# A change to a kernel

A Trainium2 kernel in raw Bass. Each change is traced through the code before it is run; then its result is given, and at the end why.

## The inputs

From the reference program:

~~~python
kernel_name = 'mk_macaron_d4_jaxref_r8_8adc66'
~~~

The reference program's inputs, by name, type and shape:

~~~text
L0_attn_x: float32 [4, 512, 128]
L0_attn_w_qkv: float32 [384, 128]
L0_attn_w_out: float32 [128, 128]
L0_attn_rel_emb: float32 [129, 8]
L0_ffn_input_patterns: float32 [1024, 128]
L0_ffn_process_input_weights: float32 [512, 1024]
L0_ffn_process_values: float32 [512, 64]
L0_ffn_output_input_weights: float32 [1024, 64]
L0_ffn_output_patterns: float32 [1024, 128]
L1_attn_Wq: float32 [128, 128]
L1_attn_Wk: float32 [128, 128]
L1_attn_Wv: float32 [128, 128]
L1_attn_Wo: float32 [128, 128]
L1_attn_Wb: float32 [128, 16]
L1_attn_bb: float32 [16]
L1_ffn_in_proj_w: float32 [384, 128]
L1_ffn_in_proj_b: float32 [384]
L1_ffn_out_proj_w: float32 [128, 128]
L1_ffn_out_proj_b: float32 [128]
L1_ffn_gate_w: float32 [8, 128]
L1_ffn_gate_b: float32 [8]
L1_ffn_expert_w: float32 [8, 128, 128]
L1_ffn_expert_b: float32 [8, 128]
L1_ffn_ln1_w: float32 [128]
L1_ffn_ln1_b: float32 [128]
L1_ffn_ln2_w: float32 [128]
L1_ffn_ln2_b: float32 [128]
L2_attn_Wqkv: float32 [384, 128]
L2_attn_Wout: float32 [128, 128]
L2_ffn_router_w: float32 [128, 8]
L2_ffn_router_b: float32 [8]
L2_ffn_w1: float32 [8, 128, 1024]
L2_ffn_b1: float32 [8, 1024]
L2_ffn_w2: float32 [8, 512, 128]
L2_ffn_b2: float32 [8, 128]
L3_attn_Wq: float32 [128, 128]
L3_attn_bq: float32 [128]
L3_attn_Wk: float32 [128, 128]
L3_attn_bk: float32 [128]
L3_attn_Wv: float32 [128, 128]
L3_attn_bv: float32 [128]
L3_attn_Wo: float32 [128, 128]
L3_attn_bo: float32 [128]
L3_ffn_wqkv: float32 [2, 128, 1536]
L3_ffn_q_scale: float32 [2, 64]
L3_ffn_k_scale: float32 [2, 64]
L3_ffn_wo: float32 [2, 512, 128]
L3_ffn_ln_g: float32 [2, 128]
L3_ffn_ln_b: float32 [2, 128]
L3_ffn_w1: float32 [2, 128, 682]
L3_ffn_b1: float32 [2, 682]
L3_ffn_w2: float32 [2, 341, 128]
L3_ffn_b2: float32 [2, 128]
~~~

## The kernel

This version passes the check below. Parts that the changes do not touch are left out, as marked.

~~~python
from contextlib import ExitStack, contextmanager
import numpy as np
import concourse.bass as bass
from concourse import mybir
F32 = mybir.dt.float32
BF16 = mybir.dt.bfloat16
ALU = mybir.AluOpType
ACT = mybir.ActivationFunctionType
AX = mybir.AxisListType
P = 128
B, L, D = 4, 512, 128
NT = L // P
H, HD = 16, 8
NI, NP_, DV = 1024, 512, 64
KI, KP = NI // 8, NP_ // 8
NE = 8
HID2 = 512
NC2 = HID2 // P
DEPTH, LH, LHD, WIN = 2, 8, 64, 64
# ... lines 20 to 22 left out
REL = 32
MAX_REL = 64
RW = 256
NEG = -1e30
EPS = 1e-5
VW = 168
# ... lines 29 to 31 left out
SCRATCH = 4096
LEVELS = [
# ... lines 34 to 40 stand in the diff
    [("l2f_rw", NE), ("l2a_qkv", 3 * D), ("l2a_out", D)],
    [("l3a_qkv", 3 * D), ("l3a_out", D), ("l3f_qkv", DEPTH * 3 * INNER), ("l3f_wo", DEPTH * 4 * D),
# ... lines 43 to 49 stand in the diff
        [("l3a_qkv_b", 3 * D), ("l3a_out_b", D), ("l3f_b2", DEPTH * D)]]
ROW_COLS = NE * D
def offsets(fields):
    at, out = 0, {}
# ... lines 54 to 65 left out
class Notes:
    def __init__(self, nc):
        self.nc, self.made = nc, []
    def __call__(self, name):
        self.made.append(self.nc.alloc_semaphore(f"{name}_{self.nc.next_id()}"))
# ... lines 71 to 73 left out
        self.at, self.w, self.n, self.parts = m.ps[:, bank, :], w, 0, []
        self.atb = m.psb[:, bank, :]
        self.spare = False
        self.note, self.filled, self.taken = notes, notes("filled"), notes("taken")
# ... lines 78 to 80 left out
    def add(self, span, **engines):
        self.parts.append((span, engines))
def program(parts, name, eng):
    total = sum(span for span, _ in parts)
    begun = 0.0
    for span, engines in parts:
        if name in engines:
# ... lines 88 to 93 stand in the diff
        steps = program(parts, name, eng)
        t = next(steps, None)
        if t is not None:
            live.append([t, i, steps])
    while live:
        first = min(live, key=lambda s: (s[0], s[1]))
        t = next(first[2], None)
        if t is None:
# ... lines 102 to 124 stand in the diff
    p, at, n = m.row_at[name]
    b = n if b is None else b
    return nc.tensor.matmul(out, m.onesb[p:p + 3, :], m.rowparts[p:p + 3, at + a:at + b], start=False, stop=True, **kw)
def bank(m, i, n=512):
    return m.ps[:, i, 0:n]
# ... lines 130 to 133 left out
def normalize(nc, m, lane, src, dst, ready=None, gain=None, shift=None, out_T=None, col_gain=None, col_shift=None):
# ... lines 135 to 137 left out
    def vector(dve):
# ... lines 139 to 142 left out
        for t in range(NT):
            nc.vector.bn_stats(w.st6[:, t, :], src[:, t, :]).then_inc(norm_step, 1)
# ... lines 145 to 175 left out
    def tensor(pe):
        yield 4.5 if gain is None else 7.0
        if f > 0:
            pe.wait_ge(lane.taken, f)
        for t in range(NT):
            pe.wait_ge(norm_ready, NT if gain is not None else t + 1)
            ins = nc.tensor.transpose(lane.at[:, t * P:(t + 1) * P], dst[:, t, :], m.weight["ident"])
        ins.then_inc(lane.filled, 1)
    def scalar(act):
        yield 6.0 if gain is None else 8.5
        act.wait_ge(lane.filled, f + 1)
        if col_gain is None:
            nc.scalar.copy(out_T, lane.at).then_inc(lane.taken, 1)
        else:
            nc.scalar.activation(out_T, lane.at, ACT.Identity, bias=col_shift, scale=col_gain).then_inc(lane.taken, 1)
    span = (7.0 if gain is None else 10.0) if out_T is not None else (5.0 if gain is None else 7.0)
    if out_T is None:
        lane.add(span, vector=vector, gpsimd=gpsimd)
    else:
        lane.add(span, vector=vector, gpsimd=gpsimd, tensor=tensor, scalar=scalar)
# ... lines 196 to 198 left out
    def tensor(pe):
        yield 0.0
        pe.wait_ge(*ready)
        if f > 0:
            pe.wait_ge(lane.taken, f)
        for t in range(NT):
            ins = nc.tensor.transpose(lane.at[:, t * P:(t + 1) * P], src[:, t, :], m.weight["ident"])
        ins.then_inc(lane.filled, 1)
    def scalar(act):
        yield 1.5
        act.wait_ge(lane.filled, f + 1)
        nc.scalar.copy(out_T, lane.at).then_inc(lane.taken, 1)
    lane.add(2.5, tensor=tensor, scalar=scalar)
# ... lines 212 to 224 left out
    def scalar(act):
        for t in range(NT):
            yield 2.0 * t + 1.0
            act.wait_ge(lane.filled, f + t + 1)
            nc.scalar.activation(q_dst[:, t, :], lane.at[:, 0:D], ACT.Copy, scale=q_scale)
            nc.scalar.copy(k_dst[:, t, :], lane.at[:, D:2 * D])
            nc.scalar.copy(v_heads(V)[:, t, :, 0:HD],
                           lane.at[:, 2 * D:3 * D].rearrange("p (h e) -> p h e", h=H)).then_inc(lane.taken, 1)
# ... lines 233 to 240 left out
    part1, split1, part2, split2, stacked = (lane.note(n) for n in ("part1", "split1", "part2", "split2", "stacked"))
# ... lines 242 to 265 left out
    def scalar(act):
        for i, (s, at) in enumerate(((0, 3), (0, 5), (1, 2))):
            yield 1.7 + 0.8 * i
            if i == 0:
                act.wait_ge(part1, 2)
            ins = nc.scalar.copy(block(s, at), block(s, 0))
        ins.then_inc(stacked, 1)
# ... lines 273 to 285 left out
    lane.add(7.5, vector=vector, scalar=scalar, gpsimd=gpsimd)
# ... lines 287 to 289 left out
def score_rows(a, h):
    return a.QX[:, q_slot(h), :], a.KX[:, h // 2, :]
def copy_q(copy, a, pair, src):
    for e in range(2):
        ins = copy(a.QX[64 * e:64 * e + 64, q_slot(2 * pair + e), :], src[64 * e:64 * e + 64, :])
# ... lines 295 to 302 left out
    lane.add(0.1, gpsimd=gpsimd)
    return cleared, 1
def turn_stacks(nc, m, lane, a, stkk, ready, cleared=None):
# ... lines 306 to 324 left out
    def scalar(act):
        for pair in range(0, 8, 2):
            yield 2.0 * pair + 0.8
            take(act, nc.scalar.copy, pair)
    def vector(dve):
        for pair in range(1, 8, 2):
            yield 2.0 * pair + 0.8
            take(dve, nc.vector.tensor_copy, pair)
    lane.add(17.0, tensor=tensor, scalar=scalar, vector=vector)
    return lane.taken, f + 8
def rope_heads(nc, m, lane, x, o, tmp, groups, interleaved, ready):
    products, turned = lane.note("products"), lane.note("roped")
# ... lines 337 to 361 left out
    def tensor(pe):
        for t in range(NT):
            yield 1.0 * t
            if t == 0 and f > 0:
                pe.wait_ge(lane.taken, f)
            for c in range(4):
                ins = nc.tensor.matmul(lane.at[:, t * P:(t + 1) * P], otok[:, c, t * P:(t + 1) * P],
                                       weight[:, c * D:(c + 1) * D], start=(c == 0), stop=(c == 3))
        ins.then_inc(lane.filled, 1)
    def vector(dve):
        yield 4.0
        dve.wait_ge(lane.filled, f + 1)
        x2 = x.rearrange("p t d -> p (t d)")
        nc.vector.tensor_tensor(x2, lane.at, x2, ALU.add).then_inc(lane.taken, 1)
    lane.add(5.0, tensor=tensor, vector=vector)
# ... lines 377 to 379 left out
    inverted = lane.note("inverted")
    def tensor(pe):
        for t in range(NT):
            yield 2.0 * t
            if f + t > 0:
                pe.wait_ge(lane.taken, f + t)
            for g in range(4):
                ins = nc.tensor.transpose(lane.at[:, g * P:(g + 1) * P], otok[:, g, t * P:(t + 1) * P], m.weight["ident"])
            ins.then_inc(lane.filled, 1)
# ... lines 389 to 398 left out
    lane.add(8.5, tensor=tensor, vector=vector)
# ... lines 400 to 408 left out
            ins = nc.tensor.transpose(lane.at[:, t * P:(t + 1) * P], ot[:, t, :], m.weight["ident"])
# ... lines 410 to 418 left out
    def scalar(act):
        yield 1.0
        act.wait_ge(lane.filled, f + 1)
        nc.scalar.copy(oT, lane.at).then_inc(lane.taken, 1)
    def vector(dve):
        yield 4.0
        dve.wait_ge(lane.filled, f + 2)
        nc.vector.tensor_tensor(dst.rearrange("p t d -> p (t d)"), lane.at, add.rearrange("p t d -> p (t d)"),
                                ALU.add).then_inc(lane.taken, 1)
    lane.add(5.0, tensor=tensor, scalar=scalar, vector=vector)
# ... lines 429 to 432 left out
    shifted, exped, gate_step, chosen = lane.note("shifted"), lane.note("exped"), lane.note("gate_step"), lane.note("chosen")
# ... lines 434 to 436 left out
    def tensor(pe):
        yield 0.0
        pe.wait_ge(lane.taken, f)
        for t in range(NT):
            nc.tensor.matmul(lg[:, t, :], src_T[:, t * P:(t + 1) * P], weight, start=True, stop=False)
            ins = add_row(nc, m, lg[:, t, :], row)
        ins.then_inc(lane.filled, 1)
    def scalar(act):
        yield 2.5
        act.wait_ge(lane.taken, f + 1)
        nc.scalar.activation(w.gp[:, :, :], w.gl[:, :, :], ACT.Exp).then_inc(exped, 1)
# ... lines 448 to 465 left out
        other, own = w.gl[:, :, :].unsqueeze(2).to_broadcast(wide), w.gl[:, :, :].unsqueeze(3).to_broadcast(wide)
# ... lines 467 to 486 left out
    lane.add(7.5, tensor=tensor, scalar=scalar, vector=vector)
# ... lines 488 to 490 left out
        ins = nc.tensor.transpose(out[:, i * P:(i + 1) * P], vals[:, c:c + 1].to_broadcast([P, P]), m.weight["ident"])
# ... lines 492 to 494 left out
        self.nc, self.m, self.w, self.vals, self.row, self.chunks, self.out = nc, m, w, vals, row, chunks, out
# ... lines 496 to 520 left out
CI, CP = NI // P, NP_ // P
def l0_ffn_pre(nc, m, lane, a, b, l):
    s, w = m.pre, m.rank_pre
    normalize(nc, m, lane, m.x[b], s.h, out_T=s.hT)
    banks = (lane.at, bank(m, 5)) if lane.spare else (lane.at,)
    N = len(banks)
    f = lane.fills(CI + 3)
    at = [banks[(f + i) % N] for i in range(CI + 3)]
    ranks = Ranks(nc, m, lane.note, w, w.acc, w.row, CI, at[CI + 2])
    T = 1.6 if N == 2 else 2.4
# ... lines 531 to 536 left out
                nc.tensor.matmul(at[i], m.weight["ip_T"][:, i * P:(i + 1) * P], s.hT, start=True,
                                 stop=True).then_inc(lane.filled, 1)
# ... lines 539 to 545 left out
    def scalar(act):
        for i in range(CI + 2):
            yield T * i + 1.0 + (1.0 if i >= CI else 0.0)
            act.wait_ge(lane.filled, f + i + 1)
            if i < CI:
                if i >= 2:
                    act.wait_ge(lane.taken, f + i - 1)
                nc.scalar.activation(w.row[:, (i % 2) * L:(i % 2 + 1) * L], at[i], ACT.Gelu,
                                     accum_out=w.acc[:, i:i + 1]).then_inc(lane.taken, 1)
            else:
                nc.scalar.copy(w.row[:, (i - CI) * L:(i - CI + 1) * L], at[i]).then_inc(lane.taken, 1)
    def vector(dve):
        for c in range(CI):
            yield R + 1.3 * c
            if c == 0:
                dve.wait_ge(lane.taken, f + CI + 2)
            ranks.compare(dve, c)
        yield R + 1.3 * CI + 1.0
        ranks.pick(dve, KI, w.acc, a.wv).then_inc(lane.taken, 1)
    lane.add(R + 1.3 * CI + 2.0, tensor=tensor, scalar=scalar, vector=vector)
def l0_ffn_core(nc, m, note, a, b, l):
    c, w = m.l0f, m.rank_core
    row_in, row, columns, shifted, exped, proc, agg_in, agg, outs_in = (note(n) for n in (
        "row_in", "row", "columns", "shifted", "exped", "proc", "agg_in", "agg", "outs_in"))
    piw_in, oiw_in = note("piw_in"), note("oiw_in")
    op_in = note("op_in")
    piw = c.piw.rearrange("p (c n) -> p c n", c=CI)
    pv = m.weight["pv"].rearrange("p (c n) -> p c n", c=CP)
    ranks = Ranks(nc, m, note, w, w.acc, w.row, CP, bank(m, 3))
    def sync(sp):
        yield 0.0
        if b == 0:
            sp.dma_start(c.piw, m.stream[:, 0:8 * NP_]).then_inc(piw_in, 16)
            sp.dma_start(c.oiw, m.stream[:, 8 * NP_:8 * NP_ + NI]).then_inc(oiw_in, 16)
            sp.dma_start(c.op, m.stream[:, 8 * NP_ + NI:8 * NP_ + 2 * NI]).then_inc(op_in, 16)
# ... lines 581 to 590 stand in the diff
        for i in range(CP):
            yield 16.2 + i
# ... lines 593 to 610 left out
    def scalar(act):
        yield 10.7
        act.wait_ge(row_in, 1)
        nc.scalar.activation(w.row, bank(m, 0), ACT.Gelu, scale=1.0 / L).then_inc(row, 1)
# ... lines 615 to 617 left out
        nc.scalar.activation(w.ex, w.acc, ACT.Exp, bias=m.nm[:, 0:1]).then_inc(exped, 1)
# ... lines 619 to 621 left out
    def vector(dve):
        yield 11.5
        dve.wait_ge(row, 1)
        for i in range(CP):
            nc.vector.scalar_tensor_tensor(out=c.diag[:, i % 2, :], in0=w.row[:, i * P:(i + 1) * P], scalar=1.0,
                                           in1=m.weight["ident"], op0=ALU.mult, op1=ALU.mult,
                                           accum_out=w.acc[:, i:i + 1]).then_inc(columns, 1)
# ... lines 629 to 645 left out
def l0_ffn_post(nc, m, lane, a, b, l):
# ... lines 647 to 667 left out
    def scalar(act):
        for i in range(2):
            yield 3.0 * i + 1.7
            act.wait_ge(lane.filled, f + i + 1)
            nc.scalar.copy(w.row[:, i * L:(i + 1) * L], lane.at).then_inc(lane.taken, 1)
    def vector(dve):
# ... lines 674 to 682 left out
        nc.vector.scalar_tensor_tensor(out=m.x[b], in0=lane.at[:, 0:D].unsqueeze(1).to_broadcast([P, NT, D]), scalar=0.5,
                                       in1=m.x[b], op0=ALU.mult, op1=ALU.add).then_inc(lane.taken, 1)
    lane.add(26.0, tensor=tensor, scalar=scalar, vector=vector)
FULL, CAUSAL, BLOCK32 = range(3)
def attend8(nc, m, note, a, kind):
# ... lines 688 to 691 left out
    elif kind == CAUSAL:
        first = [([qt], (qt + 1) * P) for qt in range(NT)]
        second = [([kt], kt * P) for kt in range(NT)]
    else:
# ... lines 696 to 702 stand in the diff
    total = GROUPS * N2
    prob8 = m.core[:, 0:PROBS * L].rearrange("p (s n) -> p s n", s=PROBS)
# ... lines 705 to 718 left out
    scores, negmax, max_split, ring_in, ring_out, av, o_out, pstep = (note(n) for n in (
# ... lines 720 to 722 left out
    def tensor(pe):
        def score(i):
            h, (qts, nk) = first_unit(i)
            q, k = score_rows(a, h)
            if i >= NS:
                pe.wait_ge(negmax, i - NS + 1)
# ... lines 729 to 736 left out
            if kind == CAUSAL:
                ins = nc.tensor.matmul(b[:, nk - P:nk], m.identb, m.negcausal, start=False, stop=True,
                                       skip_group_check=True)
# ... lines 740 to 803 left out
    def vector(dve):
        for i in range(GROUPS * N1):
            yield i + 0.5
            h, (qts, nk) = first_unit(i)
            dve.wait_ge(scores, i + 1)
            src = m.ps[:, SCORES[i % NS], 0:len(qts) * nk]
            if len(qts) > 1:
                src = src.rearrange("p (a b) -> p a b", a=len(qts))
            nc.vector.tensor_reduce(nm_of(h, qts), src, AX.X, ALU.max, negate=True).then_inc(negmax, 1)
# ... lines 813 to 828 left out
    def scalar(act):
        def take_q(g, n):
            at = turn_at(g, n)
            act.wait_ge(ring_in, at + 1)
            copy_q(nc.scalar.copy, a, 2 * g + n, m.psb[:, RING[at % NR], 0:L]).then_inc(ring_out, 1)
        def give_out(g):
            act.wait_ge(av, len(second) * (g + 1))
            nc.scalar.copy(a.otok[:, g, :], m.ps[:, OUT, :]).then_inc(o_out, 1)
# ... lines 837 to 839 left out
        for i in range(total):
# ... lines 841 to 848 left out
            if i >= PROBS and i % 4 == 0:
                act.wait_ge(av, i // 4 - 1)
            nc.scalar.activation(prob8[:, i % PROBS, 0:L - q0], m.ps[:, RING[at % NR], 0:L - q0],
                                 ACT.Exp).then_inc(ring_out, 1)
            if i >= N2 + 3 and (i - 3) % N2 == 0:
                give_out((i - 3) // N2 - 1)
        yield LEAD + total + 0.5
# ... lines 856 to 962 stand in the diff
    raw = s.raw.rearrange("p t (s n) -> p t s n", s=2)
# ... lines 964 to 972 stand in the diff
            yield 3.0 * r
            pe.wait_ge(lane.taken, f + r)
            for i in range(4):
                for qt in range(NT):
# ... lines 977 to 981 left out
    def scalar(act):
        for r in range(4):
# ... lines 984 to 990 stand in the diff
            if r == 0 and b < 2:
                sp.wait_ge(m.shear_set[a.p], 16 * m.shear_parts)
            sp.wait_ge(lane.taken, f + r + 1)
            base = RW + r * n * P * RW
            dst = shear[base:base + n * P * RW].rearrange("(h i w) -> i h w", h=n, w=RW)[:, :, 0:REL]
# ... lines 996 to 1010 stand in the diff
    norm_ready = normalize(nc, m, lane, m.x[b], y)
    tmp = [s.tmp[:, i, 0:NT * H * 4].rearrange("p (t h e) -> p t h e", t=NT, e=4) for i in range(4)]
    roped = rope_heads(nc, m, lane, heads8(y), heads8(s.h), tmp, H, True, (norm_ready, NT))
# ... lines 1014 to 1019 left out
    stacked = stack_parts(nc, m, lane, s.raw_heads, a.stkq, s.stkk, s.res, ready)
# ... lines 1021 to 1023 left out
def l1_ffn_post(nc, m, lane, a, b, l):
    s = m.post
    y = m.y[b]
    divided = divide(nc, m, lane, a.otok, s.ot)
    added = out_project(nc, m, lane, s.ot, s.oT, m.weight["l1f_out"], "l1f_out_b", y, y, divided)
# ... lines 1029 to 1033 left out
    def tensor(pe):
        for u in range(2 * NT):
            yield 2.7 * u
            t, e0 = divmod(u, 2)
            pe.wait_ge(lane.taken, f + u)
            nc.tensor.matmul(lane.at, s.hT[:, t * P:(t + 1) * P], m.weight["l1f_exp"][:, e0 * HW:(e0 + 1) * HW],
                             start=True, stop=False)
            add_row(nc, m, lane.at, "l1f_exp_b", e0 * HW, (e0 + 1) * HW).then_inc(lane.filled, 1)
# ... lines 1042 to 1071 left out
    lane.add(1.0, vector=vector2)
def l1_attn_pre(nc, m, lane, a, b, l):
    s = m.pre
    normalize(nc, m, lane, m.x[b], s.h, out_T=s.hT)
# ... lines 1076 to 1079 left out
    def tensor(pe):
        for t in range(NT):
            yield 2.5 * t
            pe.wait_ge(lane.taken, f + t)
            nc.tensor.matmul(lane.at[:, 0:3 * D + H], s.hT[:, t * P:(t + 1) * P], m.weight["l1a_qkvb"], start=True, stop=True)
            add_row(nc, m, lane.at[:, 3 * D:3 * D + H], "l1a_bb", skip_group_check=True).then_inc(lane.filled, 1)
# ... lines 1086 to 1101 left out
        nc.gpsimd.tensor_tensor(m.ss[:, 1, :], m.ss[:, 0, :], m.weight["half"], ALU.pow).then_inc(rooted, 1)
# ... lines 1103 to 1119 left out
    lane.add(36.0, tensor=tensor, scalar=scalar, gpsimd=gpsimd, vector=vector)
    stacked = stack_parts(nc, m, lane, s.raw_heads, a.stkq, s.stkk, s.res, (normed, 1))
    turned = turn_stacks(nc, m, lane, a, s.stkk, stacked)
# ... lines 1123 to 1127 left out
    lane.add(2.0, gpsimd=keep_k)
def l1_attn_core(nc, m, note, a, b, l):
    states, state_ready, zeroed, scores, masked, av, o_out = (note(n) for n in (
        "states", "state_ready", "zeroed", "scores", "masked", "av", "o_out"))
    units = [(g, t) for g in range(4) for t in range(NT)]
    U = len(units)
    order = [0, 2, 1, 3]
    state = m.core[:, 0:(NT - 1) * 4 * P].rearrange("p (t n) -> p t n", n=4 * P)
    prob = m.core[:, 2048:2048 + 2 * L].rearrange("p (s n) -> p s n", s=2)
# ... lines 1137 to 1195 left out
    def scalar(act):
        for g in range(4):
            yield NT * (g + 1) + 1.5
            act.wait_ge(av, NT * (g + 1))
            nc.scalar.copy(a.otok[:, g, :], bank(m, 4 + g % 2)).then_inc(o_out, 1)
# ... lines 1201 to 1205 left out
    normalize(nc, m, lane, m.x[b], s.h, out_T=s.hT)
# ... lines 1207 to 1231 left out
                ins = nc.tensor.transpose(lane.at[:, n * P:(n + 1) * P], s.sorted[:, t, :], m.weight["ident"])
# ... lines 1233 to 1252 left out
                                m.weight["tiles"].unsqueeze(2).to_broadcast([P, TILES, NE - 1]), ALU.is_le).then_inc(step, 1)
# ... lines 1254 to 1270 left out
    def sync(sp):
        yield 13.0
        sp.wait_ge(scattered, 16 * NT)
        sp.dma_start(s.sorted, m.sorted_in.rearrange("(t p) d -> p t d", p=P)).then_inc(sorted_in, 16)
    def scalar(act):
        for i, group in enumerate(groups):
            yield 18.0 + 2.0 * i
            act.wait_ge(lane.filled, f + i + 2)
            t0, n = group[0], len(group)
            nc.scalar.copy(a.xs[:, t0 * P:(t0 + n) * P], lane.at[:, 0:n * P]).then_inc(lane.taken, 1)
    lane.add(24.0, tensor=tensor, vector=vector, gpsimd=gpsimd, sync=sync, scalar=scalar)
# ... lines 1282 to 1286 left out
    hidden, sig, gated, mixed, out_ready, stored = (note(n) for n in ("hidden", "sig", "gated", "mixed", "out_ready", "stored"))
# ... lines 1288 to 1374 left out
    def vector(dve):
        yield 12.0
        dve.wait_ge(back, 16 * NT)
        nc.vector.scalar_tensor_tensor(out=m.x[b], in0=s.h, scalar=0.5, in1=m.x[b], op0=ALU.mult, op1=ALU.add)
    lane.add(20.0, gpsimd=gpsimd, vector=vector)
# ... lines 1380 to 1382 left out
    normalize(nc, m, lane, m.x[b], s.h, out_T=s.hT)
# ... lines 1384 to 1387 left out
    stacked = stack_parts(nc, m, lane, s.raw_heads, a.stkq, s.stkk, s.res, roped)
# ... lines 1389 to 1394 left out
    divided = divide(nc, m, lane, a.otok, m.post.ot)
# ... lines 1396 to 1401 left out
    divided = divide(nc, m, lane, a.otok, m.post.ot)
    out_project(nc, m, lane, m.post.ot, m.post.oT, m.weight["l3a_out"], "l3a_out_b", m.x[b], m.x[b], divided)
def l3_layer_pre(nc, m, lane, a, b, l):
    s = m.pre
    y = m.y[b]
    half = D // 2
# ... lines 1408 to 1411 left out
    N = len(banks)
# ... lines 1413 to 1418 left out
            ins = nc.tensor.transpose(lane.at[:, t * P:(t + 1) * P], y[:, t, :], m.weight["ident"])
# ... lines 1420 to 1429 left out
    lane.add(3.0, tensor=turn_pe, scalar=turn_act, vector=turn_dve)
# ... lines 1431 to 1435 left out
    copied, shifted, summed, rooted, step, cosed, sined, roped = (lane.note(n) for n in (
        "copied", "shifted", "summed", "rooted", "step", "cosed", "sined", "roped"))
    T = 9.0
# ... lines 1439 to 1451 left out
        def turn(t, i):
            at = fill_of(t, i)
            pe.wait_ge(roped, t + 1)
            pe.wait_ge(lane.taken, at - N + 1)
            for c in range(4):
                ins = nc.tensor.transpose(banks[at % N][:, c * P:(c + 1) * P],
                                          s.qt[:, t % 2, ((i - 3) * 4 + c) * P:((i - 3) * 4 + c + 1) * P], m.weight["ident"])
            ins.then_inc(lane.filled, 1)
# ... lines 1460 to 1497 left out
        src = banks[fill_of(t, i) % N].rearrange("p (c q) -> p c q", c=4)
        nc.scalar.copy((a.Q3 if i == 3 else a.K3)[:, :, t * P:(t + 1) * P], src).then_inc(lane.taken, 1)
    def sync(sp):
        yield T * NT
        sp.wait_ge(lane.taken, fill_of(NT - 1, 2) + 1)
        sp.dma_start(a.V3s[64:128, :, :], a.V3[0:64, :, :]).then_inc(shifted, 16)
        sp.dma_start(a.V3s[0:64, 1:NT, :], a.V3[64:128, 0:NT - 1, :]).then_inc(shifted, 16)
        yield T * (NT + 1)
        sp.wait_ge(shifted, 32)
# ... lines 1507 to 1520 left out
            nc.gpsimd.tensor_tensor(m.ss[:, 1, 0:2 * LH], m.ss[:, 0, 0:2 * LH], m.weight["half"][:, 0:2 * LH],
                                    ALU.pow).then_inc(rooted, 1)
# ... lines 1523 to 1552 left out
    units = [(c, half) for c in range(4) for half in range(2)]
    U = len(units)
    NP3, NT3 = 3, 3
    TURN, WEIGH = 2, 3
    S, PT, O = (0, 1), (2, 3), 4
    scores, negmax, exps, inverted, scaled, turned, pT_ready, av, o_out = (note(n) for n in (
        "scores", "negmax", "exps", "inverted", "scaled", "turned", "pT_ready", "av", "o_out"))
    prob = m.core[:, 0:NP3 * L].rearrange("p (s n) -> p s n", s=NP3)
    pT = m.core[:, NP3 * L:(NP3 + NT3) * L].rearrange("p (s n) -> p s n", s=NT3)
    def blocks(ap):
        return ap.rearrange("p (n k) -> p n k", n=4)
# ... lines 1564 to 1650 left out
def l3_layer_post(nc, m, lane, a, b, l):
# ... lines 1652 to 1694 left out
    def scalar(act):
        for c in range(NC3):
            yield 2.2 * c + 1.2
            act.wait_ge(lane.filled, f + c + 1)
            nc.scalar.activation(s.gel[0:size[c], c, :], lane.at[0:size[c], :], ACT.Identity,
                                 bias=b1[0:size[c], l, 1, c:c + 1]).then_inc(lane.taken, 1)
# ... lines 1701 to 1704 left out
    def vector(dve):
        for c in range(NC3):
# ... lines 1707 to 1709 left out
            nc.vector.scalar_tensor_tensor(out=s.gated[0:size[c], c, :], in0=lane.at[0:size[c], :],
                                           scalar=b1[0:size[c], l, 0, c:c + 1], in1=s.gel[0:size[c], c, :],
                                           op0=ALU.add, op1=ALU.mult).then_inc(lane.taken, 1)
# ... lines 1713 to 1716 left out
        if l == DEPTH - 1:
            yield 2.2 * 2 * NC3 + 5.5
            dve.wait_ge(lane.taken, f + 2 * NC3 + 1)
            nc.vector.scalar_tensor_tensor(out=m.x[b], in0=y, scalar=0.5, in1=m.x[b], op0=ALU.mult,
# ... lines 1721 to 1726 stand in the diff
        ("l1_ffn", l1_ffn_pre, l1_ffn_core, l1_ffn_post, 0),
        ("l2_ffn", l2_ffn_pre, l2_ffn_core, l2_ffn_post, 0), ("l2_attn", l2_attn_pre, l2_attn_core, l2_attn_post, 0),
# ... lines 1729 to 1732 left out
def macaron(nc, packs, experts, stream, rel_emb, rows, masks, rope3, qk_scale, x_in, out):
    ctx = ExitStack()
    with ctx:
        def sb(name, *shape, dt=F32):
            return ctx.enter_context(nc.sbuf_tensor(name, [P, *shape], dt))[(slice(None),) * (1 + len(shape))]
        m = Buffers()
        m.ps = ctx.enter_context(nc.psum_tensor("ps", [P, 8, 512], F32))
# ... lines 1740 to 1745 left out
        for p in range(2):
            a = Buffers()
            a.p = p
            whole = sb(f"hand{p}", 4096 + 2048 + NT * VW + 2048)
# ... lines 1750 to 1755 left out
            a.V3s = whole[:, 2048:4096].rearrange("p (t n) -> p t n", t=NT)
            a.K3 = whole[:, 4096:6144].rearrange("p (c n) -> p c n", c=4)
            s = v + NT * VW
# ... lines 1759 to 1764 stand in the diff
            a.wv, a.acc = sb(f"wv{p}", CI), sb(f"acc{p}", CI)
            hands.append(a)
        m.ring = [hands[1].whole[:, i * EXPERT:(i + 1) * EXPERT] for i in range(PLACES)]
# ... lines 1768 to 1798 left out
        post = sb("post", 4096)
# ... lines 1800 to 1825 left out
        m.aggv = sb("aggv", 2)
        m.ss, m.beta = sb("ss", 2, NT * 2 * H), sb("beta", NT, H)
        m.identb, m.negcausal, m.negblock = sb("identb", P, dt=BF16), sb("negcausal", P, dt=BF16), sb("negblock", P, dt=BF16)
# ... lines 1829 to 1834 stand in the diff
        for fields, t in zip(LEVELS, wt):
            for name, (at, n) in offsets(fields)[0].items():
# ... lines 1837 to 1843 left out
        m.shear = [nc.dram_tensor(f"shear{p}", [nrows * RW], F32).ap() for p in range(2)]
# ... lines 1845 to 1848 left out
        m.shear_set = [ctx.enter_context(nc.semaphore(f"shear{p}_set")) for p in range(2)]
        l1_loaded, l2_loaded, l3_loaded = (ctx.enter_context(nc.semaphore(f"{n}_loaded")) for n in ("l1", "l2", "l3"))
        neg = post[:, 0:512]
        notes = Notes(nc)
        first_in, small_in = notes("first_in"), notes("small_in")
        row_in, rope_in, emb_in = (ctx.enter_context(nc.semaphore(n)) for n in ("row_in", "rope_in", "emb_in"))
# ... lines 1855 to 1861 left out
        with nc.Block() as block:
            @block.sync
            def _(sp):
                sp.dma_start(m.x[0], x_in[0:1].rearrange("o (t p) d -> p (o t) d", p=P)).then_inc(first_in, 16)
                sp.dma_start(wt[0], packs[0]).then_inc(first_in, 16)
                sp.dma_start(wt[1][:, 0:L0_COLS], packs[1][:, 0:L0_COLS]).then_inc(first_in, 16)
# ... lines 1868 to 1871 left out
            def _(act):
# ... lines 1873 to 1875 left out
                act.dma_start(qs.rearrange("p l s e -> p (l s e)"),
                              qk_scale.to_broadcast([P, DEPTH * 2 * LHD])).then_inc(rope_in, 16)
            @block.gpsimd
            def _(pool):
                nc.gpsimd.memset(neg, -NEG)
                for a in hands:
                    nc.gpsimd.memset(a.whole[:, 0:4096], 0.0)
            @block.vector
            def _(dve):
# ... lines 1885 to 1890 stand in the diff
        nc.clear_and_free_semaphores(notes.made)
        nc.all_engine_barrier(sem_only=True)
        def fill_shear(p):
            def sync(sp):
                body = m.shear[p][0:(nrows - 2) * RW].rearrange("(a p w) -> p a w", p=P, w=2 * RW)
                for i in range(m.shear_parts - 1):
                    yield (i + 1) / m.shear_parts
                    sp.dma_start(body[:, i, :], neg).then_inc(m.shear_set[p], 16)
                sp.dma_start(m.shear[p][(nrows - 2) * RW:nrows * RW].rearrange("(p w) -> p w", p=1),
                             neg[0:1, :]).then_inc(m.shear_set[p], 16)
            return [(1.0, dict(sync=sync))]
        def split_rows(notes):
            row_step, row_moved = notes("row_step"), notes("row_moved")
            def vector(dve):
# ... lines 1905 to 1909 left out
                nc.vector.tensor_tensor(rowf[1], rowf[0], rowp[0], ALU.subtract).then_inc(row_step, 1)
# ... lines 1911 to 1915 left out
                nc.vector.tensor_tensor(rowf[0], rowf[1], rowp[1], ALU.subtract).then_inc(row_step, 1)
# ... lines 1917 to 1937 left out
            def tensor(pe):
                yield 0.3
                pe.wait_ge(emb_step, 2 * 6 + 2)
                nc.tensor.transpose(m.psb[:, 4, 0:REL], est, m.identb[0:REL, 0:REL]).then_inc(emb_turned, 1)
# ... lines 1942 to 1974 left out
        for k in range(-1, len(units) + 1):
# ... lines 1976 to 1986 left out
            if k >= 1:
# ... lines 1988 to 1990 left out
                if sub == len(SUBS) - 1:
                    stored = notes("stored")
                    def store(sp):
# ... lines 1994 to 1996 left out
                        sp.wait_ge(stored, 16)
# ... lines 1998 to 2008 left out
            def rows_set(sp):
                yield 0.5
                sp.dma_start(m.sorted_in.rearrange("(p t) d -> p (t d)", p=P),
                             hands[0].whole[:, 0:TILES * D]).then_inc(sorted_set, 16)
# ... lines 2013 to 2018 left out
            if k == 0:
                streams.append(split_rows(notes))
            if k == 1:
# ... lines 2022 to 2028 stand in the diff
    c = {"ident": np.eye(P, dtype=f), "tri": (i[None, :] < i[:, None]).astype(f),
# ... lines 2030 to 2046 left out
    half = np.arange(0, LHD, 2, dtype=f)
# ... lines 2048 to 2051 left out
    scale = (base[None, :].astype(np.float64) ** power[:, None]).astype(f).astype(np.float64)
# ... lines 2053 to 2059 left out
def lay_out(g, c):
# ... lines 2061 to 2066 left out
    def on_heads(a):
        out = np.zeros((4, 4, 32, a.shape[1]), a.dtype)
        out[:, :, :HD] = a.reshape(4, 4, HD, -1)
        return out.transpose(1, 2, 0, 3).reshape(P, -1)
    d = dict(c)
    d["ip_T"] = g["L0_ffn_input_patterns"].T
    d["piw_T"] = tiles(g["L0_ffn_process_input_weights"].T, 8)
# ... lines 2074 to 2080 stand in the diff
        d["l1f_" + n] = np.broadcast_to(g["L1_ffn_" + n][None, :], (P, D))
    d["l1a_qkvb"] = np.concatenate([g["L1_attn_" + n] for n in ("Wq", "Wk", "Wv", "Wb")], 1)
    d["l1a_out"] = on_heads(g["L1_attn_Wo"])
# ... lines 2084 to 2132 left out
~~~

## The check

Each version is built for the chip and then run in the instruction-level simulator with its race detector on. The run must end, and the outputs must be finite and agree with the reference within bounds. A version can fail by a data race, a semaphore race, a deadlock, NaN or inf, wrong values, a read of memory that it has not written, or a refusal by the build. The simulator fills memory that was never written with NaN and refuses most reads of bytes that still belong to an earlier tile. The race detector takes semaphore waits and drains, with what follows from them, as order. Queue order serves between TensorE's matmuls and transposes, except in the row-tile case below; on another engine it does not order a compute instruction's write after an earlier compute instruction's read, whatever the distance. It also counts as data races, when nothing orders them, two engines on one PSUM bank and 32-partition quadrant, reads included; two matmuls from different row tiles of one tiling mode into one bank and quadrant; and two Pool instructions in which different Q7 cores both read or both write the same 16 partitions, the cores being counted from each operand's start partition. A wait on an engine's compute instruction covers its earlier compute instructions. Most reads of SBUF or PSUM bytes last written under another tensor's name are refused, padding included.

## Change 1, to the kernel above

~~~diff
--- before.py
+++ after.py
@@ -34,7 +34,7 @@
     [("ident", P), ("tri", P), ("causalT", P), ("blockdiag", P), ("tri8", NE * NE), ("rope_cos", NT * 4),
      ("rope_sin", NT * 4), ("neg_half", NT), ("half", NT * 32), ("ones", P),
      ("fills", NT), ("tiles", TILES)],
-    [("ip_T", NI), ("pv", 4 * DV), ("l0_qkv", 3 * D), ("l0_out", 4 * D),
+    [("ip_T", NI), ("pv", 4 * DV), ("l0_qkv", 3 * D), ("l0_out", D),
      ("l1f_qkv", 3 * D), ("l1f_out", D), ("l1f_gate", NE), ("l1f_exp", NE * D),
      ("l1f_ln1_w", D), ("l1f_ln1_b", D), ("l1f_ln2_w", D), ("l1f_ln2_b", D),
      ("l1a_qkvb", 3 * D + H), ("l1a_out", 4 * D)],
@@ -43,7 +43,7 @@
      ("l3f_w1", DEPTH * 2 * HID3), ("l3f_b1", DEPTH * 2 * NC3), ("l3f_w2", DEPTH * NC3 * D),
      ("l3f_lng", DEPTH), ("l3f_lnb", DEPTH)],
 ]
-L0_COLS = NI + 4 * DV + 3 * D + 4 * D
+L0_COLS = NI + 4 * DV + 3 * D + D
 STREAM = [("piw_T", 8 * NP_), ("oiw_T", NI), ("op", 8 * D)]
 ROWS = [[("l1f_exp_b", NE * D)],
         [("l1f_qkv_b", 3 * D), ("l1f_out_b", D), ("l1f_gate_b", NE), ("l1a_bb", H), ("l2f_rb", NE)],
@@ -88,6 +88,21 @@
             for t in engines[name](eng):
                 yield (begun + min(t, span)) / total
         begun += span
+def in_order(name, eng, streams, order):
+    steps = [program(parts, name, eng) for parts in streams]
+    for s in steps:
+        next(s, None)
+    for i, n in runs(order):
+        for _ in range(n):
+            next(steps[i], None)
+def runs(order):
+    at = 0
+    while at < len(order):
+        end = at + 1
+        while end < len(order) and order[end].isdigit():
+            end += 1
+        yield ord(order[at]) - ord("a"), int(order[at + 1:end])
+        at = end
 def weave(name, eng, streams):
     live = []
     for i, parts in enumerate(streams):
@@ -102,23 +117,28 @@
             live.remove(first)
         else:
             first[0] = max(t, first[0])
-def slot(nc, notes, streams):
+def slot(nc, notes, streams, orders):
+    def merge(name, eng):
+        if name in orders:
+            in_order(name, eng, streams, orders[name])
+        else:
+            weave(name, eng, streams)
     with nc.Block() as block:
         @block.tensor
         def _(pe):
-            weave("tensor", pe, streams)
+            merge("tensor", pe)
         @block.vector
         def _(dve):
-            weave("vector", dve, streams)
+            merge("vector", dve)
         @block.scalar
         def _(act):
-            weave("scalar", act, streams)
+            merge("scalar", act)
         @block.gpsimd
         def _(pool):
-            weave("gpsimd", pool, streams)
+            merge("gpsimd", pool)
         @block.sync
         def _(sp):
-            weave("sync", sp, streams)
+            merge("sync", sp)
     nc.clear_and_free_semaphores(notes.made)
     nc.all_engine_barrier(sem_only=True)
 def add_row(nc, m, out, name, a=0, b=None, **kw):
@@ -581,10 +601,10 @@
             yield 30.0
             sp.wait_ge(op_in, 16)
     def tensor(pe):
-        if b == 0:
-            pe.wait_ge(piw_in, 16)
         for i in range(CI):
             yield 1.3 * i
+            if b == 0 and i == 0:
+                pe.wait_ge(piw_in, 16)
             ins = nc.tensor.matmul(bank(m, 0), a.wv[:, i:i + 1].to_broadcast([P, P]), piw[:, i, :], start=(i == 0),
                                    stop=(i == CI - 1))
         ins.then_inc(row_in, 1)
@@ -696,7 +716,7 @@
         first, second = [(list(range(NT)), P)], [(list(range(NT)), 0)]
     N1, N2 = 4 * len(first), 4 * len(second)
     LEAD = N1 + 6
-    SCORES, RING, OUT = (0, 1, 2), (3, 4), 5
+    SCORES, RING, OUT = (0, 1), (2, 3, 4), 5
     NS, NR = len(SCORES), len(RING)
     TURN_AT = max(N2 - 3, 0)
     PROBS = 8
@@ -856,107 +876,6 @@
         for g in range(max(0, (total - 4) // N2), GROUPS):
             give_out(g)
     return [(LEAD + total + 1.0, dict(tensor=tensor, vector=vector, gpsimd=gpsimd, scalar=scalar))]
-def attend_near(nc, m, note, a, heads, rows_of, value_of, place_of, sheared):
-    units = [(h, qt) for h in range(heads) for qt in range(NT)]
-    U = len(units)
-    NS, NPR, NTB, NTS, NAV, NREL = 2, 6, 2, 4, 2, 3
-    AVB = NS + NTB
-    TURN, WEIGH = 3, 5
-    def width(qt):
-        return 2 * P if qt else P
-    scores, negmax, exps, inverted, scaled, turned, pT_ready, av, o_out = (note(n) for n in (
-        "scores", "negmax", "exps", "inverted", "scaled", "turned", "pT_ready", "av", "o_out"))
-    rel_in = [note(f"rel{i}") for i in range(NREL)]
-    prob = m.core[:, 0:NPR * 2 * P].rearrange("p (a b) -> p a b", b=2 * P)
-    pT = m.core[:, NPR * 2 * P:(NPR + NTS) * 2 * P].rearrange("p (a b) -> p a b", b=2 * P)
-    rel = m.core[:, (NPR + NTS) * 2 * P:(NPR + NTS) * 2 * P + NREL * 2 * L].rearrange("p (h q j) -> p h q j", h=NREL, q=NT)
-    def sync(sp):
-        for h in range(heads):
-            yield max(0.0, NT * (h - NREL + 1) + 0.5)
-            if h >= NREL:
-                sp.wait_ge(negmax, NT * (h - NREL + 1))
-            sp.dma_start(rel[:, h % NREL], sheared(h)).then_inc(rel_in[h % NREL], 16)
-    def tensor(pe):
-        for i in range(U + WEIGH):
-            yield i
-            if i < U:
-                h, qt = units[i]
-                nk = width(qt)
-                k0 = (qt + 1) * P - nk
-                q, k = rows_of(h)
-                if i >= NS:
-                    pe.wait_ge(negmax, i - NS + 1)
-                nc.tensor.matmul(bank(m, i % NS, nk), q[:, qt * P:(qt + 1) * P], k[:, k0:k0 + nk],
-                                 start=True, stop=True).then_inc(scores, 1)
-            if TURN <= i < U + TURN:
-                u = i - TURN
-                nk = width(units[u][1])
-                pe.wait_ge(scaled, u + 1)
-                if u >= NTB:
-                    pe.wait_ge(pT_ready, u - NTB + 1)
-                for c in range(nk // P):
-                    ins = nc.tensor.transpose(m.ps[:, NS + u % NTB, c * P:(c + 1) * P],
-                                              prob[:, u % NPR, c * P:(c + 1) * P], m.weight["ident"])
-                ins.then_inc(turned, 1)
-            if i >= WEIGH:
-                u = i - WEIGH
-                h, qt = units[u]
-                nc_ = width(qt) // P
-                at, chunk, last = place_of(h)
-                pe.wait_ge(pT_ready, u + 1)
-                if at.start == 0 and qt == 0 and chunk >= NAV:
-                    pe.wait_ge(o_out, chunk - NAV + 1)
-                for c in range(nc_):
-                    ins = nc.tensor.matmul(m.ps[at, AVB + chunk % NAV, qt * P:(qt + 1) * P],
-                                           value_of(h, qt + 1 - nc_ + c), pT[:, u % NTS, c * P:(c + 1) * P],
-                                           start=(c == 0), stop=(c == nc_ - 1))
-                ins.then_inc(av, 1)
-    def scalar(act):
-        for i in range(U + TURN):
-            yield i + 0.6
-            if i < U:
-                nk = width(units[i][1])
-                act.wait_ge(negmax, i + 1)
-                if i >= NPR:
-                    act.wait_ge(turned, i - NPR + 1)
-                nc.scalar.activation(prob[:, i % NPR, 0:nk], prob[:, i % NPR, 0:nk], ACT.Exp, bias=m.nm[:, i:i + 1],
-                                     scale=-1.0, accum_out=m.sums[:, i:i + 1]).then_inc(exps, 1)
-            if i >= TURN:
-                u = i - TURN
-                nk = width(units[u][1])
-                act.wait_ge(turned, u + 1)
-                if u >= NTS:
-                    act.wait_ge(av, u - NTS + 1)
-                nc.scalar.copy(pT[:, u % NTS, 0:nk], bank(m, NS + u % NTB, nk)).then_inc(pT_ready, 1)
-    def vector(dve):
-        for i in range(U + WEIGH + 1):
-            yield i + 0.3
-            if i < U:
-                h, qt = units[i]
-                nk = width(qt)
-                dve.wait_ge(scores, i + 1)
-                if qt == 0:
-                    dve.wait_ge(rel_in[h % NREL], 16 * (h // NREL + 1))
-                if i >= NPR:
-                    dve.wait_ge(turned, i - NPR + 1)
-                nc.vector.tensor_tensor_reduce(prob[:, i % NPR, 0:nk], bank(m, i % NS, nk),
-                                               rel[:, h % NREL, qt, 2 * P - nk:2 * P], 1.0, -NEG * 4,
-                                               ALU.add, ALU.min, m.nm[:, i:i + 1]).then_inc(negmax, 1)
-            if 1 <= i <= U:
-                dve.wait_ge(exps, i)
-                nc.vector.reciprocal(m.rsum[:, i - 1:i], m.sums[:, i - 1:i]).then_inc(inverted, 1)
-                dve.wait_ge(inverted, i)
-                p = prob[:, (i - 1) % NPR, 0:width(units[i - 1][1])]
-                nc.vector.tensor_scalar(p, p, m.rsum[:, i - 1:i], None, ALU.mult).then_inc(scaled, 1)
-            if i >= WEIGH:
-                u = i - WEIGH
-                if u < U:
-                    h, qt = units[u]
-                    at, chunk, last = place_of(h)
-                    if last and qt == NT - 1:
-                        dve.wait_ge(av, u + 1)
-                        nc.vector.tensor_copy(a.otok[:, chunk, :], bank(m, AVB + chunk % NAV)).then_inc(o_out, 1)
-    return [(U + WEIGH + 1.0, dict(tensor=tensor, scalar=scalar, vector=vector, sync=sync))]
 def l0_attn_pre(nc, m, lane, a, b, l):
     s = m.pre
     normalize(nc, m, lane, m.x[b], s.h, out_T=s.hT)
@@ -964,9 +883,9 @@
     ready = project_heads(nc, m, lane, [(s.hT, m.weight["l0_qkv"], 0, 3 * D)], None, raw[:, :, 0], raw[:, :, 1], a.V,
                           -HD ** -0.5)
     stacked = stack_parts(nc, m, lane, s.raw_heads, a.stkq, s.stkk, s.res, ready)
-    turn_stacks(nc, m, lane, a, s.stkk, stacked)
+    stacks_turned = turn_stacks(nc, m, lane, a, s.stkk, stacked)
     f = lane.fills(4)
-    stored = lane.note("stored")
+    stored, moved, none_set = lane.note("stored"), lane.note("moved"), lane.note("none_set")
     shear = m.shear[a.p]
     def tensor(pe):
         for r in range(4):
@@ -984,7 +903,15 @@
             yield 3.0 * r + 2.0
             act.wait_ge(lane.filled, f + r + 1)
             nc.scalar.copy(s.rel[:, r, :], lane.at).then_inc(lane.taken, 1)
+    def vector(dve):
+        yield 0.0
+        dve.wait_ge(*stacks_turned)
+        nc.vector.memset(a.Vs[0:32, 0, :], 0.0).then_inc(none_set, 1)
     def sync(sp):
+        yield 0.1
+        sp.wait_ge(*stacks_turned)
+        sp.dma_start(a.Vs[32:128, :, :], a.V[0:96, :, :]).then_inc(moved, 16)
+        sp.dma_start(a.Vs[0:32, 1:NT, :], a.V[96:128, 0:NT - 1, :]).then_inc(moved, 16)
         n = NT * 4
         for r in range(4):
             yield 3.0 * r + 3.0
@@ -996,15 +923,133 @@
             sp.dma_start(dst, s.rel[:, r, :].rearrange("p (h r) -> p h r", h=n)).then_inc(stored, 16)
         yield 14.0
         sp.wait_ge(stored, 16 * 4)
-    lane.add(14.0, tensor=tensor, scalar=scalar, sync=sync)
+        sp.wait_ge(moved, 16 * 2)
+    lane.add(14.0, tensor=tensor, scalar=scalar, sync=sync, vector=vector)
 def l0_attn_core(nc, m, note, a, b, l):
-    def sheared(h):
-        return bass.AP(tensor=m.shear[a.p].tensor, offset=RW + ((h % 2) * 8 + h // 2) * NT * P * RW - (P - REL + 1),
-                       ap=[[RW - 1, P], [P * RW, NT], [1, 2 * P]])
-    return attend_near(nc, m, note, a, H, lambda h: score_rows(a, h), lambda h, kt: a.V[:, kt, 9 * h:9 * h + 32],
-                       lambda h: (slice(32 * (h % 4), 32 * (h % 4) + 32), h // 4, h % 4 == 3), sheared)
+    units = [(g, half) for g in range(4) for half in range(2)]
+    U = len(units)
+    BQ, BK = 32, 64
+    NPR, NTS, NREL = 3, 3, 2
+    TURN, WEIGH = 2, 3
+    S, PT, O = (0, 1), (2, 3), (4, 5)
+    scores, added, least, shifted, exps, turned, pT_ready, av, o_out = (note(n) for n in (
+        "scores", "added", "least", "shifted", "exps", "turned", "pT_ready", "av", "o_out"))
+    rel_in = [note(f"rel{i}") for i in range(NREL)]
+    prob = m.core[:, 0:NPR * L].rearrange("p (s n) -> p s n", s=NPR)
+    pT = m.core[:, NPR * L:(NPR + NTS) * L].rearrange("p (s n) -> p s n", s=NTS)
+    rel = m.core[:, (NPR + NTS) * L:(NPR + NTS) * L + NREL * 2 * L].rearrange("p (g n) -> p g n", g=NREL)
+    def blocks(half):
+        for t in (2 * half, 2 * half + 1):
+            for odd in range(2):
+                for r in range(2):
+                    yield 4 * t + 2 * r + odd, (t % 2) * 256 + odd * 128 + r * 64, (a.V if odd else a.Vs)[:, t, :], 64 * r
+    def eight(ap):
+        return ap.rearrange("p (n k) -> p n k", n=8)
+    def lows(i):
+        return m.nm[:, 8 * i:8 * i + 8]
+    def sync(sp):
+        for g in range(4):
+            yield max(0.0, 2.0 * (g - NREL + 1) + 0.6)
+            if g >= NREL:
+                sp.wait_ge(added, 2 * (g - NREL + 1))
+            for j in range(4):
+                h = 4 * g + j
+                for odd in range(2):
+                    dst = rel[BQ * j:BQ * (j + 1), g % NREL, :].rearrange("p (t o r k) -> p t o r k", t=NT, o=2, r=2)
+                    for r in range(2):
+                        src = bass.AP(tensor=m.shear[a.p].tensor,
+                                      offset=RW + ((h % 2) * 8 + h // 2) * NT * P * RW + (BQ * odd + BK * r) * RW - 1,
+                                      ap=[[RW - 1, BQ], [P * RW, NT], [1, BK]])
+                        sp.dma_start(dst[:, :, odd, r], src).then_inc(rel_in[g % NREL], 16)
+    def tensor(pe):
+        def score(i):
+            g, half = units[i]
+            out = bank(m, S[i % 2])
+            if i >= 2:
+                pe.wait_ge(added, i - 1)
+            if half == 0:
+                nc.tensor.matmul(out[:, 0:BK], m.identb, m.far, start=True, stop=True)
+            for n, at, _, _ in blocks(half):
+                for j in range(4):
+                    q, k = score_rows(a, 4 * g + j)
+                    keys = (k[:, 0:BQ].unsqueeze(1).to_broadcast([P, 2, BQ]) if n == 0 else
+                            k[:, BQ * (n - 1):BQ * (n + 1)])
+                    ins = nc.tensor.matmul(out[BQ * j:BQ * (j + 1), at:at + BK], q[:, BQ * n:BQ * (n + 1)], keys,
+                                           start=n > 0, stop=True, skip_group_check=True)
+            ins.then_inc(scores, 1)
+        def turn(u):
+            pe.wait_ge(exps, u + 1)
+            if u >= 2:
+                pe.wait_ge(pT_ready, u - 1)
+            for r in range(4):
+                ins = nc.tensor.transpose(m.ps[:, PT[u % 2], r * P:(r + 1) * P], prob[:, u % NPR, r * P:(r + 1) * P],
+                                          m.weight["ident"])
+            ins.then_inc(turned, 1)
+        def weigh(u):
+            g, half = units[u]
+            pe.wait_ge(pT_ready, u + 1)
+            if half == 0 and g >= 1:
+                pe.wait_ge(o_out, g)
+            for n, at, v, row in blocks(half):
+                for j in range(4):
+                    h = 4 * g + j
+                    col = at // P * P + BQ * j
+                    to = BQ * (n // 4 * 2 + n % 2)
+                    ins = nc.tensor.matmul(m.ps[BQ * j:BQ * (j + 1), O[row // BK], to:to + BQ], v[row:row + BK, 9 * h:9 * h + 32],
+                                           pT[row:row + BK, u % NTS, col:col + BQ], start=True, stop=True)
+            ins.then_inc(av, 1)
+        for i in range(U + WEIGH):
+            if i < U:
+                yield i
+                score(i)
+            if TURN <= i < U + TURN:
+                yield i + 0.3
+                turn(i - TURN)
+            if i >= WEIGH:
+                yield i + 0.6
+                weigh(i - WEIGH)
+    def vector(dve):
+        for i in range(U):
+            g, half = units[i]
+            p = prob[:, i % NPR, :]
+            yield i + 0.4
+            dve.wait_ge(scores, i + 1)
+            if half == 0:
+                dve.wait_ge(rel_in[g % NREL], 16 * 16 * (g // NREL + 1))
+            if i >= NPR:
+                dve.wait_ge(turned, i - NPR + 1)
+            nc.vector.tensor_tensor(p, bank(m, S[i % 2]), rel[:, g % NREL, half * L:(half + 1) * L], ALU.add).then_inc(added, 1)
+            yield i + 0.7
+            dve.wait_ge(added, i + 1)
+            nc.vector.tensor_reduce(lows(i), eight(p), AX.X, ALU.min).then_inc(least, 1)
+            yield i + 1.0
+            dve.wait_ge(least, i + 1)
+            nc.vector.tensor_tensor(eight(p), eight(p), lows(i).unsqueeze(2).to_broadcast([P, 8, BK]),
+                                    ALU.subtract).then_inc(shifted, 1)
+    def scalar(act):
+        for i in range(U + WEIGH + 1):
+            if i < U:
+                yield i + 1.4
+                act.wait_ge(shifted, i + 1)
+                nc.scalar.activation(prob[:, i % NPR, :], prob[:, i % NPR, :], ACT.Exp, scale=-1.0).then_inc(exps, 1)
+            if TURN <= i < U + TURN:
+                yield i + 1.6
+                u = i - TURN
+                act.wait_ge(turned, u + 1)
+                if u >= NTS:
+                    act.wait_ge(av, u - NTS + 1)
+                nc.scalar.copy(pT[:, u % NTS, :], bank(m, PT[u % 2])).then_inc(pT_ready, 1)
+            if i >= WEIGH and (i - WEIGH) < U and units[i - WEIGH][1] == 1:
+                yield i + 1.8
+                g = units[i - WEIGH][0]
+                act.wait_ge(av, i - WEIGH + 1)
+                own = a.otok[:, g, :].rearrange("p (t r n) -> p r t n", r=2, n=BK)
+                out = m.ps[:, O[0]:O[1] + 1, 0:L // 2].rearrange("p r (t n) -> p r t n", n=BK)
+                nc.scalar.copy(own, out).then_inc(o_out, 1)
+    return [(U + WEIGH + 2.0, dict(tensor=tensor, scalar=scalar, vector=vector, sync=sync))]
 def l0_attn_post(nc, m, lane, a, b, l):
-    project_turned(nc, m, lane, a.otok, m.weight["l0_out"], m.x[b])
+    divided = divide(nc, m, lane, a.otok, m.post.ot)
+    out_project(nc, m, lane, m.post.ot, m.post.oT, m.weight["l0_out"], None, m.x[b], m.x[b], divided)
 def l1_ffn_pre(nc, m, lane, a, b, l):
     s = m.pre
     y = m.y[b]
@@ -1721,6 +1766,8 @@
                                            op1=ALU.add).then_inc(gated, 1)
     lane.add(2.2 * 2 * NC3 + 6.0, tensor=tensor, scalar=scalar, vector=vector)
     return gated
+SLOT_ORDERS = {}
+ORDERS = []
 SUBS = [("l0_ffn", l0_ffn_pre, l0_ffn_core, l0_ffn_post, 0), ("l0_attn", l0_attn_pre, l0_attn_core, l0_attn_post, 0),
         ("l0_ffn", l0_ffn_pre, l0_ffn_core, l0_ffn_post, 0),
         ("l1_ffn", l1_ffn_pre, l1_ffn_core, l1_ffn_post, 0), ("l1_attn", l1_attn_pre, l1_attn_core, l1_attn_post, 0),
@@ -1759,6 +1806,7 @@
             a.stkq = whole[:, s:s + 2048].bitcast(BF16).rearrange("p (t h n) -> p t h n", t=NT, h=H)
             a.kraw = whole[:, s + 1024:s + 1536].rearrange("p (t n) -> p t n", t=NT)
             a.hT = whole[:, s + 1536:s + 2048]
+            a.Vs = whole[:, s:s + NT * VW].rearrange("p (t n) -> p t n", t=NT)
             a.otok2 = sb(f"otok{p}", 4 * L)
             a.otok = a.otok2.rearrange("p (c n) -> p c n", c=4)
             a.sel = sb(f"sel{p}", NT, NE)
@@ -1829,6 +1877,7 @@
         m.negwin, m.negfirst = sb("negwin", P, dt=BF16), sb("negfirst", P, dt=BF16)
         m.rotary["cos"], m.rotary["sin"] = sb("cos3", DEPTH, NT, 2, LHD), sb("sin3", DEPTH, NT, 2, LHD)
         m.EX = sb("EX", REL, dt=BF16)
+        m.far = sb("far", 64, dt=BF16)
         totals = [offsets(fields)[1] for fields in LEVELS]
         shared = sb("weights13", max(totals[1], totals[3]))
         wt = [sb("weights0", totals[0]), shared[:, 0:totals[1]], sb("weights2", totals[2]), shared[:, 0:totals[3]]]
@@ -1885,6 +1934,8 @@
                 nc.vector.memset(rowf[0], 0.0)
                 nc.vector.memset(est, 0.0)
                 nc.vector.memset(m.onesb, 1.0)
+                nc.vector.memset(m.far[:, 0:32], -NEG)
+                nc.vector.memset(m.far[:, 32:64], 0.0)
                 dve.wait_ge(small_in, 16)
                 for i, dst in enumerate((m.identb, m.negcausal, m.negblock, m.negwin, m.negfirst)):
                     nc.vector.tensor_copy(dst[:, :], mk[:, i * P:(i + 1) * P])
@@ -2022,7 +2073,7 @@
                 streams.append(make_tables(notes))
             if k in (1, 2):
                 streams.append(fill_shear(k - 1))
-            slot(nc, notes, [parts for parts in streams if parts])
+            slot(nc, notes, [parts for parts in streams if parts], ORDERS[SLOT_ORDERS[k]] if k in SLOT_ORDERS else {})
 def shape_constants():
     i = np.arange(P)
     f = np.float32
@@ -2074,7 +2125,7 @@
     d["pv"] = tiles(g["L0_ffn_process_values"], 4)
     d["oiw_T"] = on_128(g["L0_ffn_output_input_weights"].T)
     d["op"] = tiles(g["L0_ffn_output_patterns"], 8)
-    d["l0_qkv"], d["l0_out"] = g["L0_attn_w_qkv"].T, on_heads(g["L0_attn_w_out"].T)
+    d["l0_qkv"], d["l0_out"] = g["L0_attn_w_qkv"].T, g["L0_attn_w_out"].T
     d["l1f_qkv"], d["l1f_out"], d["l1f_gate"] = g["L1_ffn_in_proj_w"].T, g["L1_ffn_out_proj_w"].T, g["L1_ffn_gate_w"].T
     d["l1f_exp"] = g["L1_ffn_expert_w"].transpose(2, 0, 1).reshape(D, -1)
     for n in ("ln1_w", "ln1_b", "ln2_w", "ln2_b"):
~~~

### Trace

**Step 1. Hunks in order.**
- LEVELS / L0_COLS: `l0_out` goes from 4*D to D columns in both.
- `in_order`, `runs`, `slot(..., orders)`: an alternative merge of streams.
- l0_ffn_core: the `piw_in` wait moves behind the first yield.
- attend8: SCORES becomes banks (0,1), RING (2,3,4), OUT 5.
- attend_near is removed with its semaphores.
- l0_attn_pre: a vector memset and two DMAs fill `a.Vs`; notes `moved`, `none_set`.
- l0_attn_core: new body. Banks S 0,1; PT 2,3; O 4,5; prob, pT and rel in m.core.
- l0_attn_post: `divide` plus `out_project(..., None, ...)`.
- SLOT_ORDERS and ORDERS are empty; `a.Vs` alias; `m.far` tensor and memsets; `l0_out` layout natural.

**Step 2. Weights and merging.** The list sums to NI + 4*DV + 3*D + D, equal to the new L0_COLS. `d["l0_out"]` is now [D, D], so it fills D columns. With SLOT_ORDERS empty, `slot` receives `{}` and `merge` always calls `weave`. `in_order` never runs.

**Step 3. piw_in.** Does the first matmul still follow the wait? After `yield 1.3 * i`, `if b == 0 and i == 0` waits for 16 and only then comes the matmul. It does.

**Step 4. Writing Vs.** Vs occupies `s : s+672` of `whole`, the first part of stkq. `stacks_turned` is `(lane.taken, f + 8)`. Scalar takes pairs 0,2,4,6 and vector 1,3,5,7, so 8 increments need every copy, and each copy needs the transposes that read stkq. The following fills wait `lane.taken, f + r` with a new `f` from `lane.fills(4)`, eight above that of `stacks_turned`, so no later increment can stand in for one of the eight. The writes after stkq's reads are ordered.

The source a.V: scalar's copies precede `ready`, which precedes the stacking. The writer of the ones column and the padding is left out. If it is gpsimd work ahead of stack_parts' own gpsimd part in the same stream, the stacking wait covers it. The three destinations (32:128 all t; 0:32 t 1..3; 0:32 t 0) are disjoint and together cover Vs. `moved` is waited at 32 for two DMAs.

**Step 5. Key blocks.** Vs[p,t] holds key 128t+p-32. For n=1 (t=0, odd, r=0): keys 0..63, V rows 0..63. For n=6 (t=1, r=1, even): keys 160..223; Vs row 64 at t=1 is key 160. For n=0, Vs rows 0..31 are zeros and rows 32..63 are keys 0..31. Every mapping agrees with `k[:, BQ*(n-1):BQ*(n+1)]`.

**Step 6. Masking of n=0 and the written bits.** In half 0, `identb @ far` writes 1e30 to columns 0:32 and 0 to 32:64 with start=True over four quadrants. `blocks(0)` yields n=0 first, and its four matmuls with start=False add in their own quadrants. Could n=2's start=True spoil it? By the Trainium skill's PSUM page it clears bits, not data, and nothing accumulates on columns 0:64 afterwards. Keys -32..-1 get about 1e30 or 2e30, finite in fp32; own keys keep the minimum small, so `Exp` with scale -1 gives 0.

**Step 7. Relative terms.** The old offset gave column c = key-query+31. The new address is row*RW + k-i-1, with key-query = k-32-i, so c is again key-query+31. The smallest address is RW-1, inside the leading guard row. Negative c falls in the filled end of the previous row. Columns of `rel` are t*256+odd*128+r*64+k, the same as `at` plus half*512.

The semaphore: 4*2*2 = 16 DMAs per group give 256, and the wait is 256 for g=0,1 and 512 for g=2,3. For g=2 sync waits added 2, for g=3 added 4. Both are after vector's full wait on the earlier group, so two groups never share the count.

**Step 8. Slots of the core.**
- score(2) waits added 1; score(7) waits added 6, the reader of bank S[1] for unit 5.
- turn(2) waits pT_ready 1; turn(7) waits 6.
- add(3) waits turned 1 before reusing prob slot 0; add(7) waits 5.
- copy(3) waits av 1; copy(7) waits 5.
- weigh(2) waits o_out 1; weigh(6) waits o_out 3.

Vector's in-place chain waits added, then least, before the subtract, so its write after its own reduce's read is ordered by a semaphore. m.nm uses 64 columns, as many as the old U=64. m.core needs 6*512 + 2*1024 = 5120, below the old 5632.

**Step 9. Weigh and row tiles.** Operands start at row 0 or 64 with K=64. Are two row tiles sent into one bank and quadrant? `O[row // BK]` gives bank 4 for row 0 and bank 5 for row 64, so they are kept apart. lhsT and rhs share their start row. Outputs start at 32j with 32 rows. The transposed column is `at // P * P + BQ*j`, partition row r*64, which matches. n=6 goes to 32*(1*2+0)=64 in bank 5; the final copy maps (r=1, t=1, 0) to 128+64=192 = 32*6. All 256 columns of both banks are written before the copy.

**Step 10. Deadlock by weaving.** weigh(2g) is placed at 2g+3.6 and needs the o_out copy placed at 2g+3.8. Alone this is harmless: that copy needs weigh(2g-1) at 2g+2.6, and the scalar steps before it need PE work at 2g+2.3 or earlier. With the pre stream, a PE step just after weigh whose ACT consumer falls before the copy would close a cycle. The window is 0.2/13 = 0.0154. turn_stacks has the gap 0.8 in a total near 53.5 or 54 (one span is left out), 0.0148 to 0.0150, so slightly narrower. The weigh positions land near 23.0 to 23.3, 31.3 to 31.6 and 39.5 to 39.9. With a total of 53.5 the scalar pairs start at 22.5, 26.5, 30.5, 34.5, with 54 at 23, 27, 31, 35; none falls in the sliver of about 0.03. In the post, total 13.5, the window is 0.21 against a gap of 1.0. In l0_ffn_pre the gap is 1.0 against about 0.7. No cycle is found.

**Step 11. attend8 banks.** The printed wait and bank index use NS and NR: `i - NS + 1`, `RING[at % NR]`. Banks 0..5 remain disjoint. The ring_out waits on PE are left out.

**Step 12. Post and m.far.** `divide` divides by the row of the ones column that attend8's users also need; the group/head layout (32*(h%4), chunk h//4) is the same. Row None is decided in left-out lines; ROWS carries no `l2a_out_b`, which suggests that the l2 call passes None too. m.far is fully memset by vector in the first Block, before the barrier. It adds 128 bytes per partition.

**Step 13. Weighing.** No fault follows from the printed lines. The riskiest new access is the DMA over stkq into Vs, closed by `sp.wait_ge(*stacks_turned)`; next is the pair of row tiles, closed by `O[row // BK]`. Remaining doubt lies in left-out parts: the attend8 ring, V's padding writer, and the exact woven positions. The forecast is a pass.

Verdict before the run: it passes the check (chance of passing: 77 in 100).

### Result

The version passed the check.

## Why change 1 passed

A near version failed with a data race:

~~~text
PsumBankConflict: PSUM bank conflict (core 0): PE WRITE(ps) and the earlier PE WRITE(ps) both use PSUM bank 4, partitions 0-31, and nothing orders them: the earlier instruction is PE instruction #1100 and engine PE is only synchronized with PE instructions through #1095. PSUM collision: two Tensor Engine matmuls from different row tiles (stationary operands at SBUF partitions 0 and 64, tiling mode 64x32) write the same PSUM bank quadrant (partitions 0-31 and 0-31) without ordering. The PE array runs different row tiles of one tiling mode concurrently; on trn2 this is NRT error 1004 (PSUM_COLLISION) at 4 or more fp32 columns per matmul and silently wrong sums at 1-2 columns.
[cut]
~~~

From that version to this one:

~~~diff
--- before.py
+++ after.py
@@ -995,6 +995,6 @@
                     h = 4 * g + j
                     col = at // P * P + BQ * j
-                    at_o = BQ * (n // 2)
-                    ins = nc.tensor.matmul(m.ps[BQ * j:BQ * (j + 1), O[n % 2], at_o:at_o + BQ], v[row:row + BK, 9 * h:9 * h + 32],
+                    to = BQ * (n // 4 * 2 + n % 2)
+                    ins = nc.tensor.matmul(m.ps[BQ * j:BQ * (j + 1), O[row // BK], to:to + BQ], v[row:row + BK, 9 * h:9 * h + 32],
                                            pT[row:row + BK, u % NTS, col:col + BQ], start=True, stop=True)
             ins.then_inc(av, 1)
@@ -1044,6 +1044,6 @@
                 g = units[i - WEIGH][0]
                 act.wait_ge(av, i - WEIGH + 1)
-                own = a.otok[:, g, :].rearrange("p (n r q) -> p r n q", r=2, q=BQ)
-                out = m.ps[:, O[0]:O[1] + 1, 0:L // 2].rearrange("p r (n q) -> p r n q", q=BQ)
+                own = a.otok[:, g, :].rearrange("p (t r n) -> p r t n", r=2, n=BK)
+                out = m.ps[:, O[0]:O[1] + 1, 0:L // 2].rearrange("p r (t n) -> p r t n", n=BK)
                 nc.scalar.copy(own, out).then_inc(o_out, 1)
     return [(U + WEIGH + 2.0, dict(tensor=tensor, scalar=scalar, vector=vector, sync=sync))]
~~~

The new `weigh` contracts over 64 rows: `v[row:row + BK, ...]` with `row = 64 * r`, so its matmuls alternate between stationary operands at SBUF partitions 0 and 64. Nothing on PE waits between them. The deciding rule is in the check and the message, and the Trainium skill's PSUM page states it too: matmuls from different row tiles of one tiling mode must not write one bank and 32-partition quadrant without ordering.

The near version chose `O[n % 2]`. Since `n = 4 * t + 2 * r + odd`, that index is `odd`. In half 0, n=0 (row 0) and n=2 (row 64) then both wrote bank 4. For j=0 both wrote partitions 0-31, which is the reported conflict at 64x32; that n=0 and n=2 are the reported pair is likely, as the message gives only instruction #1100.

`O[row // BK]` sends every row-0 matmul to bank 4 and every row-64 matmul to bank 5. The columns follow: `to = BQ * (n // 4 * 2 + n % 2)` is 64t + 32·odd, and the final copy reads bank r, columns 64t..64t+63, into otok columns 128t + 64r. For n=6 that is bank 5, column 64, to otok column 192 = 32·6. The removed `attend_near` weighed with full 128-row tiles, so its matmuls had no second row tile.

On a chip. No chip run of this version is shown, and a pass in the simulator leaves that open.

The trace in hindsight. The forecast was right. Step 9 decided it: row 0 to bank 4, row 64 to bank 5. Step 10's positions follow from `WEIGH` = 3 and the span `U + WEIGH + 2.0` = 13. Steps 4, 10, 11 and 12 rested partly on left-out lines. The pass settles, for the simulator, the weaving deadlock, V's padding, the attend8 ring and the `None` row.

To carry over. When a change splits a matmul's contraction into row ranges that start at different SBUF partitions, list the start row, tiling mode, output bank and output quadrant of each matmul, and check that no two row tiles of one tiling mode share a bank and quadrant without a wait or an explicit drain. Then check that the evacuating copy follows the same layout.
